# A change to a kernel

A Trainium2 kernel in raw Bass. Each change is traced through the code before it is run; then its result is given, and at the end why.

## The inputs

From the reference program:

~~~python
kernel_name = 'mk_gnn_resnorm_d4_gnn_r32_eda0b3'
~~~

The reference program's inputs, by name, type and shape:

~~~text
x: float32 [3125, 64]
src: int32 [100000]
dst: int32 [100000]
edge_attr_16: float32 [100000, 16]
edge_attr_64: float32 [100000, 64]
edge_attr_9: float32 [100000, 9]
edge_type_64: int32 [100000]
edge_weight1: float32 [100000, 1]
L0_gnn_W_l: float32 [64, 64]
L0_gnn_b_l: float32 [64]
L0_gnn_W_r: float32 [64, 64]
L0_gnn_b_r: float32 [64]
L0_gnn_W_e: float32 [16, 64]
L0_gnn_att: float32 [4, 16]
L0_gnn_bias: float32 [64]
L0_gnn_gamma: float32 [64]
L0_gnn_beta: float32 [64]
L1_gnn_Wq: float32 [64, 128]
L1_gnn_Cqk: float32 [64, 9, 128]
L1_gnn_Cv: float32 [64, 9, 128]
L1_gnn_k_w1: float32 [64, 64]
L1_gnn_k_b1: float32 [64]
L1_gnn_k_w2: float32 [64, 128]
L1_gnn_k_b2: float32 [128]
L1_gnn_v_w1: float32 [64, 64]
L1_gnn_v_b1: float32 [64]
L1_gnn_v_w2: float32 [64, 128]
L1_gnn_v_b2: float32 [128]
L1_gnn_W_out: float32 [128, 64]
L1_gnn_W_self: float32 [64, 64]
L1_gnn_gamma: float32 [64]
L1_gnn_beta: float32 [64]
L2_gnn_Wq: float32 [64, 64]
L2_gnn_bq: float32 [64]
L2_gnn_Wk: float32 [64, 64]
L2_gnn_bk: float32 [64]
L2_gnn_Wv: float32 [64, 64]
L2_gnn_bv: float32 [64]
L2_gnn_Wo: float32 [64, 64]
L2_gnn_bo: float32 [64]
L2_gnn_Wf: float32 [64, 64]
L2_gnn_bf: float32 [64]
L2_gnn_gamma: float32 [64]
L2_gnn_beta: float32 [64]
L3_gnn_basis: float32 [64, 64, 64]
L3_gnn_comp: float32 [64, 64]
L3_gnn_bias: float32 [64]
L3_gnn_res_w: float32 [64, 64]
L3_gnn_res_b: float32 [64]
L3_gnn_gamma: float32 [64]
L3_gnn_beta: float32 [64]
~~~

## The kernel

This version passes the check below. Parts that the changes do not touch are left out, as marked.

~~~python
import concourse.bass as bass
from concourse import mybir
from contextlib import ExitStack
F32 = mybir.dt.float32
I32 = mybir.dt.int32
BF16 = mybir.dt.bfloat16
F32R = mybir.dt.float32r
U16 = mybir.dt.uint16
ALU = mybir.AluOpType
ACT = mybir.ActivationFunctionType
AX = mybir.AxisListType
NODES, EDGES, D = 3125, 100000, 64
P = 128
K = 25
NP = NODES // K
NPAD = P * K
C = 8
J = 784
NCH = J // C
EPAD = P * J
RELS = 64
# ... lines 22 to 25 left out
ROW = [s + h for s, h in zip(SUMS, HEADS)]
# ... lines 27 to 29 left out
BATCHES = (NCH - PICK_FROM) // 5
def picks(t):
    return 0 if t < PICK_FROM else (2, 1, 2, 1, 2)[(t - PICK_FROM) % 5]
PICKED = [(t, c) for t in range(NCH) for c in range(C - picks(t), C)]
# ... lines 34 to 39 stand in the diff
for _n, _w in (("W_l", 64), ("W_r", 64), ("Wq1", 128), ("W_self", 64), ("k_w1", 64), ("v_w1", 64), ("Wk", 64),
               ("Wv", 64), ("Wq2", 64), ("Wf", 64), ("Wo", 64), ("res_w", 64), ("comp", 64)):
    W_COLS[_n] = (_at, _at + _w)
    _at += _w
W_ALL = _at
V_NAMES = ["b_l", "b_r", "zero_q0", "zero_q1", "zero_s", "bk", "bv", "bq", "bf", "att", "bias0", "gamma0", "beta0",
# ... lines 46 to 52 stand in the diff
        scratch[name] = nc.dram_tensor(name, shape, dt, kind="Internal").ap()
        return scratch[name]
    xl_tab, xr_tab = dram("xl_tab", [NPAD, 64]), dram("xr_tab", [NPAD, 64])
    x1_tab, q1_tab = dram("x1_tab", [NPAD, 128]), dram("q1_tab", [NPAD, 128])
    kv_tab, q2_tab = dram("kv_tab", [NPAD, 128]), dram("q2_tab", [NPAD, 64])
    rel_tab = dram("rel_tab", [NPAD * RELS, 64])
# ... lines 59 to 64 stand in the diff
    uses = {}
    def unique(name):
        uses[name] = uses.get(name, 0) + 1
        return name if uses[name] == 1 else f"{name}_{uses[name]}"
    top = ExitStack()
    with top:
        def sb(name, shape, dt=F32, ctx=top):
            return ctx.enter_context(nc.sbuf_tensor(unique(name), shape, dt))
        X = sb("X", [P, K, D])
# ... lines 74 to 79 left out
        IDENT = sb("IDENT", [P, P])
# ... lines 81 to 84 left out
        END_AT = sb("END_AT", [P, K], I32)
        START_AT = sb("START_AT", [P, K], I32)
        FIRST_DST = sb("FIRST_DST", [P, 1], I32)
        CARRY_AT = sb("CARRY_AT", [P, 1], I32)
        PASS = sb("PASS", [P, 1])
        SC = [sb(f"SC{b}", [P, max(ROW), 1 + C]) for b in range(2)]
        parked = top.enter_context(nc.semaphore("parked"))
        open_semaphores = []
        def end_phase():
            nc.clear_and_free_semaphores(list(open_semaphores))
            open_semaphores.clear()
            nc.all_engine_barrier()
        def phase_semaphore(name):
            sem = nc.alloc_semaphore(unique(name))
# ... lines 99 to 106 left out
        class Steps:
            def __init__(self, eng, sem, base=0):
                self.eng, self.sem, self.base, self.n = eng, sem, base, 0
            def do(self, ins):
                ins.then_inc(self.sem, 1)
                self.n += 1
                return ins
            def wait(self, back=0):
                self.eng.wait_ge(self.sem, self.base + (self.n - back))
# ... lines 116 to 129 left out
        def wait(eng, sem, value):
            if not isinstance(value, int) or value > 0:
                eng.wait_ge(sem, value)
                if eng is nc.sync and not isinstance(value, int):
                    eng.sem_inc(parked, 1)
# ... lines 135 to 150 left out
        with ExitStack() as ctx:
            def s(name):
                return phase_semaphore(name)
# ... lines 154 to 161 left out
            AT_SEG = sb("AT_SEG", [P, KT], I32, ctx)
# ... lines 163 to 174 left out
            with nc.Block() as block:
# ... lines 176 to 207 left out
                def _(pool):
# ... lines 209 to 212 left out
                    nc.gpsimd.affine_select(out=IDENT[:, :], in_=IDENT[:, :], compare_op=ALU.not_equal, fill=1.0,
                                            base=0, pattern=[[-1, P]], channel_multiplier=1).then_inc(consts, 1)
                    nc.gpsimd.memset(ZERO[:, :], 0.0).then_inc(zeroed, 1)
                    for l in range(4):
                        at = sum(ROW[:l])
                        nc.gpsimd.memset(NULL[:, at:at + SUMS[l]], 0.0).then_inc(nulled, 1)
                        nc.gpsimd.memset(NULL[:, at + SUMS[l]:at + ROW[l]], NEG).then_inc(nulled, 1)
                    for part, (k0, k1) in enumerate(PARTS):
                        pool.wait_ge(seg_known, min(part, len(SEARCH) - 1) + 1)
                        for k in range(k0, k1):
                            pool.indirect_dma_start(
                                out=GS[:, k, :], out_offset=None, in_=segments,
                                in_offset=bass.IndirectOffsetOnAxis(ap=AT_SEG[:, k:k + 1], axis=0),
# ... lines 226 to 286 left out
                def _(pe):
                    pe.wait_ge(diagonal, 1)
                    nc.tensor.matmul(FB[:, 0:SEGS], ONES[:, :], FD[:, :, :].rearrange("p q c -> p (q c)"),
                                     start=True, stop=True).then_inc(firsts_out, 1)
                    pe.wait_ge(loaded, 64)
                    nc.tensor.transpose(PR[0][0:64, 0:64], wcol("res_w"), IDENT[0:64, 0:64]).then_inc(tposed, 1)
                    nc.tensor.transpose(PR[1][0:64, 0:64], wcol("comp"), IDENT[0:64, 0:64]).then_inc(tposed, 1)
        def project(weights, n_out, biases, tables, keep, spread_at=None, spread_tab=spread, width=64, relations=None, pieces=None):
            per = 512 // n_out
            units = [(k, min(per, K - k)) for k in range(0, K, per)]
            with ExitStack() as ctx:
                def s(name):
                    return phase_semaphore(name)
# ... lines 300 to 302 left out
                if doubles:
                    XD = sb("XD", [P, K * D, 2], F32, ctx)
                    doubled = s("doubled")
# ... lines 306 to 312 left out
                if pieces is not None:
# ... lines 314 to 316 left out
                    numbered, kv_high, kv_rest, kv_middle, kv_low = (s("numbered"), s("kv_high"), s("kv_rest"),
# ... lines 318 to 321 left out
                with nc.Block() as block:
# ... lines 323 to 351 left out
                    def _(act):
                        for g, (k0, m) in enumerate(GROUPS):
                            act.wait_ge(t_done, g + 1)
                            nc.scalar.activation(XT[:, k0 * P:(k0 + m) * P], PT[g % 2][0:64, 0:m * P], ACT.Copy)\
                              .then_inc(t_copied, 1)
                        if pieces is not None:
                            act.wait_ge(m_copied, len(units))
                            nc.scalar.activation(KV3[:, :, 0, :], TAB[:, :, 0:128], ACT.Copy).then_inc(kv_high, 1)
                        if relations is not None:
                            for g in range(8):
                                if pieces is not None and g == 1:
                                    act.wait_ge(kv_rest, 1)
                                    nc.scalar.activation(KV3[:, :, 1, :], REST[:, :, :], ACT.Copy).then_inc(kv_middle, 1)
                                act.wait_ge(rel_w, g + 1)
                                nc.scalar.activation(whi_all[:, :, 8 * g:8 * g + 8],
                                                     PW[g % 2][:, :].rearrange("i (o r) -> i r o", o=8), ACT.Copy)\
                                  .then_inc(rel_hi, 1)
                    @block.vector
                    def _(v):
                        if doubles:
                            nc.vector.tensor_copy(XD[:, :, :], X[:, :, :].rearrange("p k f -> p (k f)").unsqueeze(2)
                                                  .to_broadcast([P, K * D, 2])).then_inc(doubled, 1)
                        for u, (k0, m) in enumerate(units):
                            v.wait_ge(m_done, u + 1)
                            nc.vector.tensor_tensor(
                                TAB[:, k0:k0 + m, :],
                                PO[u % 4][:, 0:m * n_out].rearrange("p (k n) -> p k n", k=m),
                                biases.unsqueeze(1).to_broadcast([P, m, n_out]), ALU.add).then_inc(m_copied, 1)
# ... lines 380 to 383 left out
                        if pieces is not None:
                            v.wait_ge(numbered, 1)
                            nc.vector.tensor_copy(NODE_F[:, :], NODE[:, :])\
                              .then_inc(numbered, 1)
# ... lines 388 to 402 left out
                    def _(pool):
                        if pieces is not None:
                            nc.gpsimd.iota(NODE[:, :], [[1, K]], base=0, channel_multiplier=K).then_inc(numbered, 1)
                        if spread_at is not None:
                            pool.wait_ge(spread_zeroed, 16 * BLANKS)
                            for k in range(K):
                                pool.wait_ge(m_copied, k // per + 1)
                                pool.indirect_dma_start(
                                    out=spread_tab, in_=TAB[:, k, spread_at:spread_at + width], in_offset=None,
                                    out_offset=bass.IndirectOffsetOnAxis(ap=START_AT[:, k:k + 1], axis=0),
                                    bounds_check=EPAD - 1, oob_is_err=False).then_inc(scattered, 16)
                            pool.wait_ge(scattered, 16 * K)
                    @block.sync
                    def _(sp):
                        for tab in doubles:
                            sp.wait_ge(doubled, 1)
                            sp.dma_start(tab.rearrange("(p k) f -> p (k f)", k=K),
                                         XD[:, :, :].rearrange("p n a -> p (n a)")).then_inc(stored, 16)
                        if relations is not None:
                            for a in range(2):
                                sp.dma_start(BASIS[:, 64 * a:64 * a + 64, :], basis).then_inc(basis_in, 16)
                        made = [(tab, at, width) for tab, at, width in tables if at is not None]
                        k0 = 0
                        for ready in (len(units) // 2, len(units)):
                            sp.wait_ge(m_copied, ready)
                            k1 = min(ready * per, K)
                            for tab, at, width in made:
                                sp.dma_start(tab.rearrange("(p k) f -> p k f", k=K)[:, k0:k1, :],
                                             TAB[:, k0:k1, at:at + width]).then_inc(stored, 16)
# ... lines 432 to 438 stand in the diff
                XT = sb("XT", [64, NPAD], F32, ctx)
                XT2 = sb("XT2", [P, NPAD], F32R, ctx)
                XX = sb("XX", [P, K, 2, 64], F32, ctx)
                YS = [sb(f"YS{b}", [P, RELS * 64], F32, ctx) for b in range(2)]
                PT = [ctx.enter_context(nc.psum_tensor(unique(f"PT{b}"), [P, 512], F32)) for b in range(2)]
                PO = [ctx.enter_context(nc.psum_tensor(unique(f"PO{b}"), [P, 512], F32)) for b in range(6)]
                first_doubled, doubled = s("first_doubled"), s("doubled")
                t_done, t_copied, t_high, t_split = s("t_done"), s("t_copied"), s("t_high"), s("t_split")
# ... lines 447 to 452 stand in the diff
                with nc.Block() as block:
                    @block.gpsimd
                    def _(pool):
# ... lines 456 to 461 stand in the diff
                            k0, m = GROUPS[g]
                            if g == 0:
                                pe.wait_ge(first_doubled, 2)
                            else:
                                pe.wait_ge(doubled, 2 * g)
                            if g >= 2:
                                pe.wait_ge(t_split, g - 1)
                                pe.wait_ge(t_copied, g - 1)
                            for c in range(m):
                                last = nc.tensor.transpose(
                                    PT[g % 2][:, c * P:(c + 1) * P],
                                    XX[:, k0 + c, :, :].rearrange("p a f -> p (a f)"), IDENT[:, :])
                            last.then_inc(t_done, 1)
# ... lines 475 to 520 left out
                    def _(v):
# ... lines 522 to 527 left out
                        for a in range(2):
                            nc.vector.tensor_copy(XX[:, 0:4, a, :], X[:, 0:4, :]).then_inc(first_doubled, 1)
# ... lines 530 to 540 left out
                        for r in range(4):
                            m = min(8 * r + 8, K) - 8 * r
                            v.wait_ge(res_done, r + 1)
                            nc.vector.tensor_tensor(
                                KEEP[:, 8 * r:8 * r + m, :], PT[r % 2][:, 0:m * 64].rearrange("p (k n) -> p k n", k=m),
                                vec("res_b").unsqueeze(1).to_broadcast([P, m, 64]), ALU.add).then_inc(res_copied, 1)
                        v.wait_ge(res_copied, 4)
                        nc.vector.tensor_scalar(KEEP[:, :, :], KEEP[:, :, :], 0.0, None, ALU.max)\
# ... lines 549 to 554 stand in the diff
                            sp.dma_start(rel_v[k, :, :], YS[k % 2][:, :]).then_inc(stored[k % 2], 16)
                        sp.wait_ge(stored[0], 16 * ((K + 1) // 2))
                        sp.wait_ge(stored[1], 16 * (K // 2))
        def row_view(tab, t):
            return tab.rearrange("(p j) f -> p j f", j=J)[:, bass.ds(t * C, C), :]
        def before(n, b):
            return n - (1 - b)
        class Edges:
            def __init__(self, ctx, layer, tables, indices, deep=2):
# ... lines 564 to 600 left out
                self.rows_in = [[self.sem(f"rows{g}_in{d}") for d in range(deep)] for g in range(len(tables))]
                self.ready, self.a_steps, self.b_steps = self.sem("ready"), self.sem("a_steps"), self.sem("b_steps")
                self.args_ready, self.exps_ready = self.sem("args_ready"), self.sem("exps_ready")
                self.decays_ready, self.scanned = self.sem("decays_ready"), self.sem("scanned")
# ... lines 605 to 624 left out
            def sem(self, name):
                return phase_semaphore(name)
            def pair(self, name, shape, dt=F32):
                return [sb(f"{name}{b}", shape, dt, self.ctx) for b in range(2)]
            def several(self, name, shape, dt=F32):
                return [sb(f"{name}{d}", shape, dt, self.ctx) for d in range(self.deep)]
            def place(self, t, n, b):
                return (b, n) if self.deep == 2 else (t % self.deep, t // self.deep)
# ... lines 633 to 635 left out
            def bank(self, name):
                return self.ctx.enter_context(nc.psum_tensor(unique(name), [P, 512], F32))
# ... lines 638 to 648 left out
            def first_rows(self, pool, table):
                pool.indirect_dma_start(out=self.FIRST[:, :], out_offset=None, in_=table,
                                        in_offset=bass.IndirectOffsetOnAxis(ap=FIRST_DST[:, 0:1], axis=0))\
# ... lines 652 to 657 left out
            def turn(self, act, t, n, b, first):
# ... lines 659 to 693 left out
            def gathers(self, pool):
                def step(t, n, b, first, last):
# ... lines 696 to 702 left out
                    for c in range(C):
                        for g, (tab, _, which) in enumerate(self.tables):
                            pool.indirect_dma_start(
                                out=self.G[g][b][:, c, :], out_offset=None, in_=tab,
                                in_offset=bass.IndirectOffsetOnAxis(ap=self.IDX[which][b][:, c:c + 1], axis=0),
# ... lines 708 to 716 left out
            def gather(self, pool, t, columns, index, freed):
                d = t % self.deep
                wait(pool, freed, t + 1 - self.deep)
                tab = self.tables[0][0]
                for c in range(columns):
                    at = t * C + c
                    pool.indirect_dma_start(
                        out=self.G[0][d][:, c, :], out_offset=None, in_=tab,
                        in_offset=bass.IndirectOffsetOnAxis(ap=index[:, at:at + 1], axis=0),
                    ).then_inc(self.rows_in[0][d], 16)
# ... lines 727 to 743 left out
            def sums(self, v, t, n, b, first, rows, weight=None):
# ... lines 745 to 749 left out
                if weight is None:
                    w = self.EX[b][:, 1, :, :].unsqueeze(2).to_broadcast([P, H, CH, C])
                    ins = nc.vector.tensor_tensor(
# ... lines 753 to 908 left out
                    def _(pool):
                        e.first_rows(pool, xr_tab)
                        wait(pool, src_in, 16)
                        for t in range(NCH):
                            e.gather(pool, t, C, SRC, e.weighted)
# ... lines 914 to 1048 left out
        def edges_2(src_ap, src8_ap, KV3, NODE_F):
            with ExitStack() as ctx:
                e = Edges(ctx, 2, [(kv_tab, 128, "src")], {}, 4)
                N = slice(0, NP)
                SRC = sb("SRC", [P, J], I32, ctx)
                SRC8, ID16 = e.pair("SRC8", [P, 8 * P], I32), e.pair("ID16", [P, 8 * P], U16)
                HOT = sb("HOT", [P, K, 8 * P], BF16, ctx)
                FIFTHS = [range(5 * q, 5 * q + 5) for q in range(5)]
                TURNED = sb("TURNED", [P, 8 * P], F32, ctx)
                PICK, BACK = (ctx.enter_context(nc.psum_tensor(unique(name), [P, 8 * P], F32)) for name in ("PICK", "BACK"))
                src_in, narrowed, compared = e.sem("src_in"), e.sem("narrowed"), e.sem("compared")
                src8_in = [e.sem(f"src8_in{b}") for b in range(2)]
                read, taken, turned_back, placed = e.sem("read"), e.sem("taken"), e.sem("turned_back"), e.sem("placed")
                with nc.Block() as block:
# ... lines 1063 to 1081 left out
                    def _(pool):
                        e.first_rows(pool, q2_tab)
                        wait(pool, src_in, 16)
                        for t in range(NCH):
                            e.gather(pool, t, C - picks(t), SRC, e.scanned)
                    @block.tensor
                    def _(pe):
                        def pick(i, q):
# ... lines 1090 to 1092 left out
                            for k in FIFTHS[q]:
                                for piece in range(3):
                                    for half in range(2):
                                        edges_ = slice(512 * half, 512 * half + 512)
                                        ins = nc.tensor.matmul(PICK[:, edges_], KV3[N, k, piece, :], HOT[N, k, edges_],
# ... lines 1098 to 1100 left out
                        def turn_back(i):
                            wait(pe, taken, i + 1)
                            wait(pe, placed, 5 * i)
                            for q in range(8):
                                ins = nc.tensor.transpose(BACK[:, q * P:(q + 1) * P], TURNED[:, q * P:(q + 1) * P],
                                                          IDENT[:, :])
                            ins.then_inc(turned_back, 1)
# ... lines 1108 to 1116 left out
                    def _(act):
                        def narrow(i):
                            wait(act, src8_in[i % 2], (i // 2 + 1) * 16)
                            wait(act, compared, 5 * (i - 1))
                            nc.scalar.activation(ID16[i % 2][:, :], SRC8[i % 2][:, :], ACT.Copy).then_inc(narrowed, 1)
                        def take(i):
                            wait(act, read, 5 * i + 5)
                            wait(act, turned_back, i)
                            nc.scalar.activation(TURNED[:, :], PICK[:, :], ACT.Copy).then_inc(taken, 1)
                        def place(t):
                            at, m = PICK_AT[t] % 8, picks(t)
                            wait(act, turned_back, PICK_AT[t] // 8 + 1)
                            wait(act, e.scanned, t - 3)
                            nc.scalar.activation(e.G[0][t % 4][:, C - m:C, :],
                                                 BACK[:, at * P:(at + m) * P].rearrange("p (c f) -> p c f", c=m),
                                                 ACT.Copy).then_inc(placed, 1)
# ... lines 1133 to 1149 left out
                    def _(v):
                        def compare(at, ks):
                            i, q = divmod(at, 5)
                            if i < BATCHES:
                                wait(v, narrowed, i + 1)
                                wait(v, read, 5 * (i - 1) + q + 1)
                                for k in ks:
                                    ins = nc.vector.tensor_scalar(HOT[N, k, :], ID16[i % 2][N, :], NODE_F[N, k:k + 1],
                                                                  None, ALU.is_equal)
                                if k == FIFTHS[q][-1]:
                                    ins.then_inc(compared, 1)
# ... lines 1161 to 1164 left out
                        def scores(t, n, b, first):
                            st = Steps(v, e.a_steps, t * 2)
                            d = t % 4
                            wait(v, e.rows_in[0][d], ROWS_AT[t] * 16)
                            if picks(t):
                                wait(v, placed, t - PICK_FROM + 1)
# ... lines 1171 to 1173 left out
                            st.then(nc.vector.tensor_reduce(e.LG[:, :, 0:C].rearrange("p h j -> p j h"),
                                                            e.T1[:, :, :].rearrange("p j (h c) -> p j h c", c=CH),
                                                            AX.X, ALU.add))
# ... lines 1177 to 1180 left out
                        def step(t, n, b, first, last):
                            fifth = FIFTHS[(t + 2) % 5]
                            e.expand(v, t, n, b, first)
                            scores(t, n, b, first)
                            compare(t + 2, fifth[0:3])
# ... lines 1186 to 1231 stand in the diff
                e = Edges(ctx, 1, [(x1_tab, 128, "src")], {"src": src_ap})
                WKV = e.pair("WKV", [P, C, 256])
                Q = e.pair("Q", [P, C, 128])
                FIRST_Q = sb("FIRST_Q", [P, 128], F32, ctx)
                SRC = sb("SRC", [P, J], I32, ctx)
                SAME_HERE = e.pair("SAME_HERE", [P, C])
                SHB, XF = e.pair("SHB", [P, 4, C * P]), e.pair("XF", [P, 4, C * P])
                SH_LAST, LAST = sb("SH_LAST", [P, C * P], F32, ctx), sb("LAST", [P, C * P], F32, ctx)
                RW = e.pair("RW", [P, C, 256])
# ... lines 1241 to 1248 left out
                turned, made = e.sem("turned"), e.sem("made")
# ... lines 1250 to 1254 left out
                src_in, flagged, broken = e.sem("src_in"), e.sem("flagged"), e.sem("broken")
# ... lines 1256 to 1258 left out
                with nc.Block() as block:
                    @block.sync
                    def _(sp):
                        sp.dma_start(SRC[:, :], src_ap).then_inc(src_in, 16)
                        sp.dma_start(CF[:, :, :], cfix[0:4 * P, :].rearrange("(k p) n -> p k n", p=P))\
                          .then_inc(w_in, 16)
                        sp.dma_start(CF_LAST, cfix[4 * P:5 * P, :]).then_inc(w_in, 16)
                        def step(t, n, b, first, last):
                            if not first:
                                wait(sp, made, t * 2 - 2)
                            if t == 1:
                                wait(sp, e.rows_in[0][0], 16 * C)
# ... lines 1271 to 1278 left out
                            if not first:
                                wait(sp, made, t * 2 - 1)
                            sp.dma_start(SH_LAST[:, :], ea9t[bass.ds(t, 1), 0, 4 * C * P:5 * C * P]
                                         .to_broadcast([P, C * P])).then_inc(last_in, 16)
# ... lines 1283 to 1287 left out
                    def _(pool):
                        pool.indirect_dma_start(out=FIRST_Q[:, :], out_offset=None, in_=q1_tab,
                                                in_offset=bass.IndirectOffsetOnAxis(ap=FIRST_DST[:, 0:1], axis=0))\
                            .then_inc(first_q_in, 16)
                        wait(pool, src_in, 16)
# ... lines 1293 to 1296 left out
                        def messages(t, n, b):
                            wait(pool, e.exps_ready, t + 1)
                            wait(pool, col_used, t * 2 + 2)
                            wait(pool, e.scanned, t)
# ... lines 1301 to 1308 left out
                        def step(t, n, b, first, last):
                            wait(pool, turned, t - 1)
                            for col in range(C):
# ... lines 1312 to 1316 left out
                                at = t * C + col
                                pool.indirect_dma_start(
                                    out=e.G[0][b][:, col, :], out_offset=None, in_=x1_tab,
                                    in_offset=bass.IndirectOffsetOnAxis(ap=SRC[:, at:at + 1], axis=0),
# ... lines 1321 to 1326 left out
                    def _(pe):
                        wait(pe, w_in, 32)
                        wait(pe, cf_lo, 1)
                        def turn(t, n, b, first):
                            wait(pe, e.rows_in[0][b], (n + 1) * (16 * C))
                            if not first:
                                wait(pe, made, t * 2)
                            for c in range(C):
                                last = nc.tensor.transpose(
                                    XT[:, c * P:(c + 1) * P],
                                    e.G[0][b][:, c, :], IDENT[:, :])
                            last.then_inc(turned, 1)
# ... lines 1339 to 1556 left out
        def finish_layer(layer):
# ... lines 1558 to 1563 left out
            with ExitStack() as ctx:
                def s(name):
                    return phase_semaphore(name)
                def bank(name):
                    return ctx.enter_context(nc.psum_tensor(unique(name), [P, 512], F32))
# ... lines 1569 to 1590 left out
                MERGES = GROUPS if project_agg else GROUPS[0:5] + [(20, 5)]
# ... lines 1592 to 1603 left out
                N = slice(0, NP)
# ... lines 1605 to 1609 left out
                with nc.Block() as block:
                    @block.gpsimd
                    def _(pool):
                        carry_at = 6 if layer == 1 else 4
                        for k in range(K):
                            if k == carry_at:
                                pool.wait_ge(carry_nulled[layer], 16 * NULL_PARTS[layer])
                                pool.wait_ge(c_row, groups)
                                pool.indirect_dma_start(
                                    out=tab, in_=CROW[:, :], in_offset=None,
                                    out_offset=bass.IndirectOffsetOnAxis(ap=CARRY_AT[:, 0:1], axis=0),
                                    bounds_check=NPAD - 1, oob_is_err=False).then_inc(carried, 16)
                            pool.indirect_dma_start(
                                out=GN[:, k, :], out_offset=None, in_=scan_tabs[layer],
                                in_offset=bass.IndirectOffsetOnAxis(ap=END_AT[:, k:k + 1], axis=0),
                            ).then_inc(rows_in[min(k // 4, LAST)], 16)
                    @block.sync
                    def _(sp):
                        sp.wait_ge(carried, 16)
                        sp.dma_start(GC[:, :, :], tab.rearrange("(p k) f -> p k f", k=K)).then_inc(carry_in, 16)
                        if layer == 0:
                            null_carries(sp, 1, 0)
                        if layer == 1:
                            null_carries(sp, 2, 0)
                            null_carries(sp, 3, 0)
                        if layer == 3:
                            sp.wait_ge(done, 1)
                            sp.dma_start(out.rearrange("(p k) f -> p k f", k=K), X[N, :, :]).then_inc(stored, 16)
                            sp.wait_ge(stored, 16)
# ... lines 1639 to 1737 left out
                    def _(v):
# ... lines 1739 to 1873 left out
                        for g, (k0, m) in enumerate(MERGES):
                            if layer < 2:
                                for ahead in ([0, 1] if g == 0 else [g + 1] if g < AHEAD else [g] if g > AHEAD else []):
                                    v.wait_ge(rows_in[ahead], 16 * MERGES[ahead][1])
                                    arguments(ahead)
                            else:
                                v.wait_ge(rows_in[g], 16 * m)
# ... lines 1881 to 1889 left out
                        if batch_norm:
# ... lines 1891 to 1917 left out
                            tt(X[N, :, :], SQ[N, :, :], rs, ALU.mult).then_inc(done, 1)
# ... lines 1919 to 1933 left out
        rel_weights = ExitStack()
        WHI = sb("WHI", [P, RELS, 64], F32R, rel_weights)
        WLO = sb("WLO", [P, RELS, 64], F32R, rel_weights)
        layer_2 = ExitStack()
        KV3 = sb("KV3", [P, K, 3, 128], BF16, layer_2)
        NODE_F = sb("NODE_F", [P, K], F32, layer_2)
        project(wcol("Wk", "Wf"), 256, vec("bk", 4), [(kv_tab, 0, 128), (q2_tab, 128, 64)], 192,
                128, relations=(WHI, WLO), pieces=(KV3, NODE_F))
        end_phase()
        edges_2(src, src8, KV3, NODE_F)
        layer_2.close()
# ... lines 1945 to 1954 stand in the diff
_VECS = ["L0_gnn_b_l", "L0_gnn_b_r", None, None, None, "L2_gnn_bk", "L2_gnn_bv", "L2_gnn_bq", "L2_gnn_bf",
         "L0_gnn_att", "L0_gnn_bias", "L0_gnn_gamma", "L0_gnn_beta", "L1_gnn_gamma", "L1_gnn_beta", "L2_gnn_bo",
         "L2_gnn_gamma", "L2_gnn_beta", "L3_gnn_bias", "L3_gnn_res_b", "L3_gnn_gamma", "L3_gnn_beta"]
def kernel(**inputs):
    import numpy as np
    import concourse.bacc as bacc
    from concourse.bass_utils import run_bass_kernel_spmd
    a = {k: np.asarray(v) for k, v in inputs.items()}
    f32 = np.float32
    def padded(v, rows):
        return np.concatenate([v, np.zeros((rows - v.shape[0],) + v.shape[1:], v.dtype)])
# ... lines 1966 to 1968 left out
    w64 = np.concatenate([a["L0_gnn_W_l"], a["L0_gnn_W_r"], a["L1_gnn_Wq"], a["L1_gnn_W_self"], a["L1_gnn_k_w1"],
                          a["L1_gnn_v_w1"], a["L2_gnn_Wk"], a["L2_gnn_Wv"], a["L2_gnn_Wq"], a["L2_gnn_Wf"],
                          a["L2_gnn_Wo"], a["L3_gnn_res_w"], a["L3_gnn_comp"]], axis=1)
    we8 = np.zeros((C, 16, C, D), f32)
    for c in range(C):
        we8[c, :, c, :] = a["L0_gnn_W_e"]
    w2 = np.zeros((P, 256), f32)
    w2[0:64, 0:128], w2[64:128, 128:256] = a["L1_gnn_k_w2"], a["L1_gnn_v_w2"]
    arrays = {
        "x": padded(a["x"], NPAD),
        "dst_shifted": np.concatenate([np.full(1, -1, np.int32), dst, np.full(EPAD - EDGES + J, NODES, np.int32)]),
        "src": padded(a["src"].astype(np.int32), EPAD).reshape(P, J),
        "ea16t": padded(a["edge_attr_16"], EPAD).reshape(P, NCH, C, 16).transpose(1, 2, 3, 0).reshape(NCH, P, P),
        "ea64t": padded(a["edge_attr_64"], EPAD).reshape(P, NCH, C // 2, 2, 64).transpose(1, 3, 4, 2, 0)
                 .reshape(NCH, P, 4 * P),
        "ea9t": padded(np.concatenate([a["edge_attr_9"], np.zeros((EDGES, 1), f32)], axis=1), EPAD)
                .reshape(P, NCH, C, 5, 2).transpose(1, 4, 3, 2, 0).reshape(NCH, 2, 5 * C * P),
        "etype": padded(a["edge_type_64"].astype(np.int32), EPAD).reshape(P, J),
# ... lines 1987 to 1992 stand in the diff
                .reshape(SH, 64, 256)),
        "w1": np.concatenate([np.concatenate([a["L1_gnn_k_w1"], a["L1_gnn_v_w1"]], axis=1)] * 2),
        "w2": w2,
        "b1": np.concatenate([a["L1_gnn_k_b1"], a["L1_gnn_v_b1"]]).reshape(P, 1),
        "b2": np.concatenate([a["L1_gnn_k_b2"], a["L1_gnn_v_b2"]]).reshape(1, 256),
        "wout": a["L1_gnn_W_out"],
        "vecs": np.concatenate([np.zeros(64, f32) if n is None else a[n].reshape(64) for n in _VECS])
                .reshape(1, V_ALL),
        "basis": a["L3_gnn_basis"],
# ... lines 2002 to 2009 left out
    graph_kernel(nc, out=out, **args)
    r = run_bass_kernel_spmd(nc, [arrays], core_ids=[0])
    return r.results[0]["out"]
~~~

## The check

Each version is built for the chip and then run in the instruction-level simulator with its race detector on. The run must end, and the outputs must be finite and agree with the reference within bounds. A version can fail by a data race, a semaphore race, a deadlock, NaN or inf, wrong values, a read of memory that it has not written, or a refusal by the build. The simulator fills memory that was never written with NaN and refuses most reads of bytes that still belong to an earlier tile.

## Change 1, to the kernel above

~~~diff
--- before.py
+++ after.py
@@ -34,6 +34,23 @@
 PICK_AT = [sum(picks(q) for q in range(t)) for t in range(NCH)]
 ROWS_AT = [sum(C - picks(q) for q in range(t % 4, t + 1, 4)) for t in range(NCH)]
 assert len(PICKED) == 8 * BATCHES
+BATCHES3 = 13
+MASKS = RELS // 4
+MASKED_CHUNKS = 88
+MASKS_AT = [BATCHES3 * MASKS * min(t, MASKED_CHUNKS) // MASKED_CHUNKS for t in range(NCH + 1)]
+LAST_MASK = [max(t for t in range(NCH) if MASKS_AT[t] < MASKS * (i + 1)) for i in range(BATCHES3)]
+def columns_made():
+    made, left = [0] * NCH, 0
+    for t in range(NCH):
+        left += 8 * LAST_MASK.count(t - 3)
+        made[t] = min(left, 2 if left > 8 or left > NCH - 1 - t else 1)
+        left -= made[t]
+    return made
+MADE_IN = columns_made()
+MADE_COLS = [(t, c) for t in range(NCH) for c in range(C - MADE_IN[t], C)]
+MADE_AT = [sum(MADE_IN[:t]) for t in range(NCH + 1)]
+ROWS3_AT = [sum(C - MADE_IN[q] for q in range(t % 4, t + 1, 4)) for t in range(NCH)]
+assert len(MADE_COLS) == 8 * BATCHES3
 assert NP * K == NODES and NCH % 2 == 0 and EPAD >= EDGES
 W_COLS = {}
 _at = 0
@@ -46,7 +63,7 @@
            "gamma1", "beta1", "bo", "gamma2", "beta2", "bias3", "res_b", "gamma3", "beta3"]
 V_AT = {n: i * 64 for i, n in enumerate(V_NAMES)}
 V_ALL = 64 * len(V_NAMES)
-def graph_kernel(nc, x, dst_shifted, src, ea16t, ea64t, ea9t, etype, ew, src8, w64, we8, cfix, w1, w2, b1, b2, wout, vecs, basis,
+def graph_kernel(nc, x, dst_shifted, src, ea16t, ea64t, ea9t, etype, ew, src8, type8, w64, we8, cfix, w1, w2, b1, b2, wout, vecs, basis,
                  out):
     scratch = {}
     def dram(name, shape, dt=F32):
@@ -59,6 +76,7 @@
     scan_tabs = [dram(f"scan{l}", [EPAD, ROW[l]]) for l in range(4)]
     carry_tabs = [dram(f"carry{l}", [NPAD, ROW[l]]) for l in range(4)]
     relidx = dram("relidx", [P, J], I32)
+    x3_tab = dram("x3_tab", [NPAD, 64])
     spread = dram("spread", [EPAD, 64])
     spread_q = dram("spread_q", [EPAD, 128])
     wkv_tab = dram("wkv_tab", [EPAD, 256])
@@ -432,7 +450,7 @@
                             k0 = k1
                         sp.wait_ge(stored, 16 * (len(doubles) + 2 * len(made)))
                         sp.wait_ge(spread_zeroed, 16 * BLANKS)
-        def project_relations(WHI, WLO):
+        def project_relations(WHI, WLO, SRC_X, XG, xg_in):
             with ExitStack() as ctx:
                 def s(name):
                     return phase_semaphore(name)
@@ -447,6 +465,7 @@
                 m_done, act_copied, dve_copied = s("m_done"), s("act_copied"), s("dve_copied")
                 stored = [s("stored0"), s("stored1")]
                 res_done, res_copied = s("res_done"), s("res_copied")
+                src_in, x_stored = s("src_in"), s("x_stored")
                 rel_v = rel_tab.rearrange("(p k r) f -> k p (r f)", k=K, r=RELS)
                 whi, wlo = (w[:, :, :].rearrange("i r o -> i (r o)") for w in (WHI, WLO))
                 TURN_AT = {4 * g + 2: g + 2 for g in range(len(GROUPS) - 2)}
@@ -456,6 +475,14 @@
                         for k0, m in GROUPS[1:]:
                             nc.gpsimd.tensor_copy(XX[:, k0:k0 + m, 0, :], X[:, k0:k0 + m, :]).then_inc(doubled, 1)
                             nc.gpsimd.tensor_copy(XX[:, k0:k0 + m, 1, :], X[:, k0:k0 + m, :]).then_inc(doubled, 1)
+                        pool.wait_ge(src_in, 16)
+                        pool.wait_ge(x_stored, 16)
+                        for j, (t, c) in enumerate(MADE_COLS):
+                            at = t * C + c
+                            pool.indirect_dma_start(
+                                out=XG[:, j, :], out_offset=None, in_=x3_tab,
+                                in_offset=bass.IndirectOffsetOnAxis(ap=SRC_X[:, at:at + 1], axis=0),
+                            ).then_inc(xg_in, 16)
                     @block.tensor
                     def _(pe):
                         def turn(g):
@@ -549,6 +576,8 @@
                           .then_inc(res_copied, 1)
                     @block.sync
                     def _(sp):
+                        sp.dma_start(x3_tab.rearrange("(p k) f -> p k f", k=K), X[:, :, :]).then_inc(x_stored, 16)
+                        sp.dma_start(SRC_X[:, :], src).then_inc(src_in, 16)
                         for k in range(K):
                             sp.wait_ge(act_copied, 4 * k + 4)
                             sp.wait_ge(dve_copied, 4 * k + 4)
@@ -1186,46 +1215,168 @@
                             e.sums(v, t, n, b, first, e.G[0][t % 4][:, :, 64:128])
                             compare(t + 2, fifth[3:5])
                         all_chunks(step)
-        def edges_3():
+        def edges_3(WHI, WLO, XG, xg_in):
             with ExitStack() as ctx:
                 e = Edges(ctx, 3, [(rel_tab, 64, "rel")], {}, 4)
                 REL, rel_in = sb("REL", [P, J], I32, ctx), e.sem("rel_in")
-                EW_IN = sb("EW_IN", [P, J], F32, ctx)
-                EW = ctx.enter_context(nc.psum_tensor(unique("EW"), [P, 1024], F32))
-                ew_in, ew_turned = e.sem("ew_in"), e.sem("ew_turned")
+                EW, ew_in = sb("EW", [P, J], F32, ctx), e.sem("ew_in")
+                W2 = sb("W2", [P, MASKS, 2, 64], F32, ctx)
+                TWO = sb("TWO", [P, 64], F32, ctx)
+                CODE_OF, CODE_OF_F = sb("CODE_OF", [P, MASKS], I32, ctx), sb("CODE_OF_F", [P, MASKS], F32, ctx)
+                TYPE8 = e.pair("TYPE8", [P, 8 * P], I32)
+                UPPER, CODE = e.pair("UPPER", [P, 8 * P]), e.pair("CODE", [P, 8 * P])
+                X8 = e.pair("X8", [P, 8 * P])
+                XM = [sb(f"XM{m}", [P, 8 * P], F32, ctx) for m in range(4)]
+                TURNED = sb("TURNED", [P, 8 * P], F32, ctx)
+                XT8, MADE = (ctx.enter_context(nc.psum_tensor(unique(name), [P, 1024], F32)) for name in ("XT8", "MADE"))
+                BACK = [e.bank(f"BACK{b}") for b in range(2)]
+                type8_in = [e.sem(f"type8_in{b}") for b in range(2)]
+                numbered, weights_made, halved, coded = (e.sem("numbered"), e.sem("weights_made"), e.sem("halved"),
+                                                         e.sem("coded"))
+                x_turned, x_copied = e.sem("x_turned"), e.sem("x_copied")
+                masked, used, taken = e.sem("masked"), e.sem("used"), e.sem("taken")
+                turned_back, placed = e.sem("turned_back"), e.sem("placed")
                 with nc.Block() as block:
                     @block.sync
                     def _(sp):
+                        def load_types(i):
+                            wait(sp, coded, i - 1)
+                            sp.dma_start(TYPE8[i % 2][:, :], type8[i:i + 1, :].to_broadcast([P, 8 * P]))\
+                              .then_inc(type8_in[i % 2], 16)
                         sp.dma_start(REL[:, :], relidx).then_inc(rel_in, 16)
-                        sp.dma_start(EW_IN[:, :], ew).then_inc(ew_in, 16)
+                        sp.dma_start(EW[:, :], ew).then_inc(ew_in, 16)
+                        load_types(0)
+                        load_types(1)
                         for t in range(NCH):
+                            for i in range(2, BATCHES3):
+                                if t == LAST_MASK[i - 2] + 1:
+                                    load_types(i)
                             e.send_rows(sp, t)
                         e.drain_stores(sp)
                     @block.gpsimd
                     def _(pool):
+                        nc.gpsimd.iota(CODE_OF[:, :], [[2, MASKS]], base=0, channel_multiplier=0).then_inc(numbered, 1)
                         wait(pool, rel_in, 16)
                         for t in range(NCH):
-                            e.gather(pool, t, C, REL, e.scanned)
+                            e.gather(pool, t, C - MADE_IN[t], REL, e.scanned)
+                    @block.tensor
+                    def _(pe):
+                        def turn(i):
+                            wait(pe, x_copied, i)
+                            for q in range(8):
+                                ins = nc.tensor.transpose(
+                                    XT8[:, q * P:(q + 1) * P],
+                                    XG[:, 8 * i + q, :].unsqueeze(1).to_broadcast([P, 2, 64]), IDENT[:, :])
+                            ins.then_inc(x_turned, 1)
+                        def multiply(i, c):
+                            wait(pe, masked, MASKS * i + c + 1)
+                            for h in range(2):
+                                ins = nc.tensor.matmul(MADE[:, h * 512:(h + 1) * 512],
+                                                       W2[:, c, :, :].rearrange("p b f -> p (b f)"),
+                                                       XM[c % 4][:, h * 512:(h + 1) * 512], start=(c == 0),
+                                                       stop=(c == MASKS - 1))
+                            ins.then_inc(used, 1)
+                        def turn_back(i):
+                            wait(pe, taken, i + 1)
+                            wait(pe, placed, 8 * (i - 1))
+                            for q in range(8):
+                                ins = nc.tensor.matmul(BACK[i % 2][:, q * 64:(q + 1) * 64], TURNED[:, q * P:(q + 1) * P],
+                                                       TWO[:, :], start=True, stop=True)
+                            ins.then_inc(turned_back, 1)
+                        wait(pe, xg_in, 16 * 8 * BATCHES3)
+                        turn(0)
+                        wait(pe, weights_made, 4)
+                        for i in range(BATCHES3):
+                            if i >= 1:
+                                turn_back(i - 1)
+                            for c in range(MASKS):
+                                multiply(i, c)
+                                if c == 1 and i + 1 < BATCHES3:
+                                    turn(i + 1)
+                        turn_back(BATCHES3 - 1)
                     @block.scalar
                     def _(act):
+                        def copy_rows(i):
+                            wait(act, x_turned, i + 1)
+                            wait(act, masked, MASKS * (i - 1))
+                            nc.scalar.activation(X8[i % 2][:, :], XT8[:, :], ACT.Copy).then_inc(x_copied, 1)
+                        def place(t):
+                            for j in range(MADE_AT[t], MADE_AT[t + 1]):
+                                wait(act, turned_back, j // 8 + 1)
+                                wait(act, e.scanned, t - 3)
+                                nc.scalar.activation(e.G[0][t % 4][:, MADE_COLS[j][1], :],
+                                                     BACK[j // 8 % 2][:, j % 8 * 64:(j % 8 + 1) * 64], ACT.Copy)\
+                                  .then_inc(placed, 1)
+                        copy_rows(0)
                         wait(act, e.ready, e.N_READY)
                         def step(t, n, b, first, last):
                             e.factors(act, t, n, b, first)
+                            for i in range(1, BATCHES3):
+                                if t == (LAST_MASK[i - 2] if i >= 2 else -1) + 3:
+                                    copy_rows(i)
+                            if t + 1 < NCH:
+                                place(t + 1)
                             e.store_rows(act, t, n, b, t < 4)
                         all_chunks(step)
                     @block.vector
                     def _(v):
                         e.constants(nc.vector)
+                        wait(v, numbered, 1)
+                        for a in range(2):
+                            rows = slice(64 * a, 64 * a + 64)
+                            nc.vector.tensor_scalar(CODE_OF_F[rows, :], CODE_OF[rows, :], float(a), None, ALU.add)\
+                              .then_inc(numbered, 1)
+                            nc.vector.tensor_copy(TWO[rows, :], IDENT[rows, 64 * a:64 * a + 64]).then_inc(weights_made, 1)
+                        def make_weights():
+                            for a in range(2):
+                                rows = slice(64 * a, 64 * a + 64)
+                                half = lambda w: w[rows, :, :].rearrange("p (b c a) f -> p c b a f", b=2, a=2)[:, :, :, a, :]
+                                nc.vector.tensor_tensor(W2[rows, :, :, :], half(WHI).bitcast(F32), half(WLO).bitcast(F32),
+                                                        ALU.add).then_inc(weights_made, 1)
+                        def read_types(i):
+                            wait(v, type8_in[i % 2], (i // 2 + 1) * 16)
+                            wait(v, taken, i - 1)
+                            nc.vector.tensor_scalar(UPPER[i % 2][:, :], TYPE8[i % 2][:, :], 32.0, None, ALU.is_ge)\
+                              .then_inc(halved, 1)
+                            wait(v, masked, MASKS * (i - 1))
+                            wait(v, halved, i + 1)
+                            nc.vector.scalar_tensor_tensor(out=CODE[i % 2][:, :], in0=UPPER[i % 2][:, :], scalar=-32.0,
+                                                           in1=TYPE8[i % 2][:, :], op0=ALU.mult, op1=ALU.add)\
+                              .then_inc(coded, 1)
+                        def mask(j):
+                            i, c = divmod(j, MASKS)
+                            wait(v, coded, i + 1)
+                            wait(v, x_copied, i + 1)
+                            wait(v, used, j - 3)
+                            nc.vector.scalar_tensor_tensor(out=XM[c % 4][:, :], in0=CODE[i % 2][:, :],
+                                                           scalar=CODE_OF_F[:, c:c + 1], in1=X8[i % 2][:, :],
+                                                           op0=ALU.is_equal, op1=ALU.mult).then_inc(masked, 1)
+                        def take(i):
+                            wait(v, used, MASKS * (i + 1))
+                            wait(v, turned_back, i)
+                            nc.vector.scalar_tensor_tensor(out=TURNED[:, :], in0=UPPER[i % 2][:, :],
+                                                           scalar=CODE_OF_F[:, 0:1], in1=MADE[:, :],
+                                                           op0=ALU.is_equal, op1=ALU.mult).then_inc(taken, 1)
+                        wait(v, numbered, 3)
+                        read_types(0)
+                        read_types(1)
                         wait(v, e.ready, e.N_READY)
                         wait(v, ew_in, 16)
-                        for a in (0, 512):
-                            nc.vector.tensor_copy(EW[:, a:min(a + 512, J)], EW_IN[:, a:min(a + 512, J)])\
-                              .then_inc(ew_turned, 1)
-                        wait(v, ew_turned, 2)
                         def step(t, n, b, first, last):
-                            d, m = e.place(t, n, b)
-                            wait(v, e.rows_in[0][d], (m + 1) * (16 * C))
+                            d = t % 4
+                            wait(v, e.rows_in[0][d], ROWS3_AT[t] * 16)
+                            if MADE_IN[t]:
+                                wait(v, placed, MADE_AT[t + 1])
                             e.sums(v, t, n, b, first, e.G[0][d][:, :, :], EW[:, bass.ds(t * C, C)])
+                            if t == 0:
+                                make_weights()
+                            for i in range(BATCHES3):
+                                if t == LAST_MASK[i] + 1:
+                                    take(i)
+                                    if i + 2 < BATCHES3:
+                                        read_types(i + 2)
+                            for j in range(MASKS_AT[t], MASKS_AT[t + 1]):
+                                mask(j)
                         all_chunks(step)
         def edges_1(src_ap):
             with ExitStack() as ctx:
@@ -1945,10 +2096,13 @@
         end_phase()
         finish_layer(2)
         end_phase()
-        project_relations(WHI, WLO)
+        SRC_X = sb("SRC_X", [P, J], I32, rel_weights)
+        XG = sb("XG", [P, 8 * BATCHES3, 64], F32, rel_weights)
+        xg_in = top.enter_context(nc.semaphore("xg_in"))
+        project_relations(WHI, WLO, SRC_X, XG, xg_in)
+        end_phase()
+        edges_3(WHI, WLO, XG, xg_in)
         rel_weights.close()
-        end_phase()
-        edges_3()
         end_phase()
         finish_layer(3)
         end_phase()
@@ -1987,6 +2141,8 @@
         "ew": padded(a["edge_weight1"], EPAD).reshape(P, J),
         "src8": np.stack([padded(a["src"].astype(np.int32), EPAD).reshape(P, J)[:, t * C + c] for t, c in PICKED])
                 .reshape(BATCHES, 8 * P),
+        "type8": np.stack([padded(a["edge_type_64"].astype(np.int32), EPAD).reshape(P, J)[:, t * C + c]
+                           for t, c in MADE_COLS]).reshape(BATCHES3, 8 * P),
         "w64": w64,
         "we8": we8.reshape(P, C * D),
         "cfix": paired(np.concatenate([a["L1_gnn_Cqk"].transpose(1, 0, 2), a["L1_gnn_Cv"].transpose(1, 0, 2)], axis=2)
~~~

### Trace

1. Hunks in order.
 - Constants: BATCHES3=13, MASKS=16, MASKS_AT, LAST_MASK, MADE_IN, MADE_COLS, MADE_AT, ROWS3_AT.
 - Signature: `type8` is added. DRAM: `x3_tab`.
 - project_relations: SP stores X to x3_tab and loads SRC_X; Pool issues 104 gathers into XG, counted by `xg_in`.
 - edges_3: EW moves from PSUM to SBUF. New SBUF W2, TWO, CODE_OF(_F), TYPE8, UPPER, CODE, X8, XM[4], TURNED; PSUM XT8 (2 banks), MADE (2), BACK (2); new PE work and new semaphores.
 - Call site: SRC_X, XG and xg_in are created, and `rel_weights.close()` moves after edges_3.
 - Host: the `type8` array.

2. Constants. NCH=98 and MASKS_AT[t]=floor(208·min(t,88)/88). LAST_MASK is 6, 13, 20, 27, 33, 40, 47, 54, 60, 67, 74, 81, 87, so eight columns become available at t=9, 16, 23, 30, 36, 43, 50, 57, 63, 70, 77, 84, 90. Run by hand: t=9..15 make one each (left 1); t=16 sees 9 and makes 2. At t=63 left is 11, then 9, then 7. At t=90 left is 11→9, t=91 →7, t=92 (7>5) →5, t=93 (5>4) →3, then one each at 94, 95 and 96. The total is 104, so the assert holds.

3. Arithmetic. `CODE_OF` holds 0,2,..,30, and half a adds a, giving code 2c+a. UPPER is r≥32 and CODE is r−32·UPPER. The rearrange `(b c a)` gives relation 32b+2c+a at W2[64a+i, c, b, f], so MADE row 64b+f holds the message of relation 32b+code. `take` compares UPPER with CODE_OF_F[:,0], which is b on half b, and zeroes the wrong half. TWO is two stacked identities, so the matmul adds the halves and gives edges by 64. For r=37: UPPER 1, CODE 5, c=2, a=1, b=1, and 32+4+1=37. Values match x[src] times W_r, provided WHI and WLO repeat on both halves. The printed `BASIS[:, 64 * a:64 * a + 64, :]` loads both halves; the WLO writes are left out.

4. Gather into XG. Pool waits `src_in` 16 and `x_stored` 16, each from one DMA, so index and table have landed. Node p·K+k is row `(p k)` of x3_tab. X is complete after finish_layer(2) and its barrier. The gathers are first read in the next phase: is anything then unordered? `xg_in` is made with `nc.semaphore` on `top`, not `phase_semaphore`, so end_phase does not clear it. PE waits 16·8·13=1664, exactly 104·16, before its first read. SRC_X and XG are released only after edges_3. Closed by `wait(pe, xg_in, 16 * 8 * BATCHES3)`.

5. Rows of G. Gather fills columns 0..C−m−1 and `place` fills C−m..C−1 of slot t%4. Both wait for scanned ≥ t−3, so the previous tenant t−4 is finished. ROWS3_AT counts the gathered columns of every fourth chunk, and the next gather on that semaphore follows a scan that waited for the former count. Vector also waits `placed` at MADE_AT[t+1]. For t=16: MADE_AT[16]=7, MADE_AT[17]=9, and j=7 and 8 go to columns 6 and 7, matching MADE_COLS.

6. XM and MADE. Mask j uses slot j%4 and waits used ≥ j−3, so j−4 has been multiplied. `multiply` waits masked 16i+c+1 and increments once after both halves. `take(i)` waits used 16(i+1). Before `multiply(i+1, 0)` overwrites MADE, PE runs `turn_back(i)`, which waits taken i+1. The two 512-column groups are in separate banks, with start only at c=0. The PSUM page of the Trainium skill says start clears a whole bank's written bits; BACK shares one bank among eight groups, but each is a single complete matmul, so nothing is lost.

7. XT8, X8, BACK and TURNED. `turn(i)` waits x_copied i before rewriting XT8. `copy_rows(i)` waits masked 16(i−1), so X8[i%2] has no reader from batch i−2. `turn_back(i)` waits placed 8(i−1), so BACK[i%2] has been read out before PE writes its bank. `take(i)` waits turned_back i before overwriting TURNED. Each engine pair on a bank is ordered, so no collision appears.

8. Types. `load_types(i)` waits coded i−1, which follows both reads of batch i−2. `read_types(i)` waits taken i−1 for UPPER and masked 16(i−1) for CODE; `halved` i+1 orders UPPER before the second op. The first pair, i=0 and 1, meets skipped waits. `numbered` reaches 1 from Pool, and Vector's two increments follow that wait, so value 3 is unambiguous.

9. Can the cycle lock? At t=0 Vector makes weights, then masks 0 and 1; PE has weights_made 4, multiplies both, and runs turn(1); ACT's copy_rows(1) comes at step 2. Middle: Vector step 27 issues masks 63, 64 and 65 before take(3) in step 28. Mask 65 needs used 62, which does not need take(3). In step 28 read_types(5) needs SP's load at t=28, after send_rows(27); ACT's place(28) needs only batch 2, taken at step 21.
 copy_rows(5) at ACT step 30 needs turn(5), after mask 65, issued at Vector step 27, and turn_back(3) from step 28. Last: take(12) in step 88; turn_back(12) needs placed 88, batches up to 10, done well before; batch 12 is first placed for chunk 91 or later, by ACT step 90. No cycle among the printed lines; send_rows, store_rows and factors bodies are left out.

10. Legality. scalar_tensor_tensor in `take` has one PSUM tensor input, MADE, within the PSUM page's one-input rule; its other input and pointer are SBUF from partition 0. W2's add has inputs both starting at partition 0 or both at 64, so same quadrant, three free dims as in `sums`. Same-size bitcast is sound. EW now in SBUF is read by Vector beside G, both from partition 0. `turn` gives transpose a `[P, 2, 64]` input with step 0 in the middle dim: a legal element step along a partition, 128 columns in all. Whether the builder checks the rank of that operand is not shown; the Trainium skill does not say.

11. Space and first writes. edges_3 adds six PSUM banks in place of two; what Edges takes for layer 3 is left out. SBUF grows by about 127 KiB of named buffers, the kept 32 KiB of weights included; top's full size cannot be formed. Every new buffer has a writer before its first read: TWO and W2 through weights_made 4, X8 through x_copied, TYPE8 through type8_in. X covers all 128 partitions from the padded load, as far as shown.

12. Weighing. No ordering gap, count error or index error survived. The residual doubts are the broadcast transpose operand and the unseen space total, neither shown to fail. The riskiest new access is PE reading XG across a phase boundary, closed by the wait for 1664 on an uncleared semaphore. The forecast is that the version passes.

Verdict before the run: it passes the check (chance of passing: 77 in 100).

### Result

The version was refused by the build.

~~~text
AssertionError: matmul: the stationary operand (lhsT) lowers to [[6656, 128], [0, 2], [1, 64]], which must be a [K, M] pattern with exactly one free dimension (got 3 dims including the partition dim); slice or rearrange lhsT so its free dims merge (the compiler back end: "RHS AP can only have one free dimension")
  line 2104, in graph_kernel: edges_3(WHI, WLO, XG, xg_in)
  line 1262, in edges_3: @block.tensor
  line 1287, in _: turn(0)
  line 1267, in turn: ins = nc.tensor.transpose(
~~~

## Trying a fix

The message rejects the stationary operand of a matmul with pattern [[6656, 128], [0, 2], [1, 64]]. XG holds 104 rows of 64, hence the partition step 6656 over 128 partitions; `unsqueeze(1).to_broadcast([P, 2, 64])` supplies [0, 2] before [1, 64]. Steps 0 and 1 cannot merge, so two free dimensions remain where one is allowed. The traceback reaches this through `turn(0)`, a line that the change added. A repair must put each transposed row on partitions 0 to 63 and again on 64 to 127. Two transposes of the plain [P, 64] slice do that through the output's start partition. Doubling XG itself would take another 26 KiB per partition. W2 viewed as "p (b f)" is contiguous, and the TURNED slice has one free dimension, so neither repeats the slip.

~~~diff
--- before.py
+++ after.py
@@ -1265,7 +1265,8 @@
                             wait(pe, x_copied, i)
                             for q in range(8):
-                                ins = nc.tensor.transpose(
-                                    XT8[:, q * P:(q + 1) * P],
-                                    XG[:, 8 * i + q, :].unsqueeze(1).to_broadcast([P, 2, 64]), IDENT[:, :])
+                                for a in range(2):
+                                    ins = nc.tensor.transpose(
+                                        XT8[64 * a:64 * a + 64, q * P:(q + 1) * P],
+                                        XG[:, 8 * i + q, :], IDENT[:, :])
                             ins.then_inc(x_turned, 1)
                         def multiply(i, c):
~~~

Each stationary operand becomes [[6656, 128], [1, 64]], and sixteen transposes fill all 128 partitions of XT8. The one increment stays on the last transpose, so no count changes and no memory is added. The new risk is the output at partition 64, a column tile that the printed kernel uses nowhere else. Because the build stopped here, a later operand refusal or a race could still be hidden. Passing remains more likely than not. Chance of passing: 72 in 100.

The patched version was refused by the build.

~~~text
DOES NOT COMPILE: (Matmult: I-36167)Source Kernel "kernel:"File "kernel.py",line 1268 [INTERNAL_ERROR] [NCC_IBIR151] PSUM partition on transpose matrix multiplication outputs must be 0, got partition 64 instead!
[cut]
~~~

### A second try, on top of the first

The first fault is gone: the stationary slice with one free dimension was accepted, but the patch fell short at its output. The new message, which is cut, names kernel line 1268 and says that the PSUM partition of a transpose output must be 0, not 64. The first try's `for a in range(2)` gives `XT8[64 * a:64 * a + 64, ...]`, so a = 1 starts at 64. The upper rows must still be made; this try makes them without transpose mode. A plain matmul does it: XG[:, 8 * i + q, :] transposed times IDENT is the same 64 by 128 block, and the Trainium skill's TensorE page lets an ordinary output's start partition choose the column tile. Each matmul is a complete group with start and stop, as in `turn_back`. No other printed transpose output starts off partition 0.

~~~diff
--- before.py
+++ after.py
@@ -1266,7 +1266,7 @@
                             for q in range(8):
                                 for a in range(2):
-                                    ins = nc.tensor.transpose(
+                                    ins = nc.tensor.matmul(
                                         XT8[64 * a:64 * a + 64, q * P:(q + 1) * P],
-                                        XG[:, 8 * i + q, :], IDENT[:, :])
+                                        XG[:, 8 * i + q, :], IDENT[:, :], start=True, stop=True)
                             ins.then_inc(x_turned, 1)
                         def multiply(i, c):
~~~

The refusal names transpose outputs only, and the patched instruction is an ordinary matmul of 64 columns on a 64-partition column tile. Start clears written bits, not finished data, so neighbouring blocks in a bank survive. Counts and space stay as they were. The risks are an fp32 product with the identity that is rounded rather than passed through, an unseen rule on column tiles, and a fault in the simulator not yet reached. Passing is more likely than not. Chance of passing: 74 in 100.

The patched version passed the check.

The run confirms that an ordinary fp32 matmul against `IDENT` may write `XT8` from partition 64 and that the values stay within bounds, though the patched version was not run on a chip. It does not show that the product equals the transpose bit for bit. The patch cures the fault and keeps the change, its waits and its space. It gives up transpose mode, and each batch takes sixteen instructions in place of eight. Doubling the rows in SBUF before one transpose, as `XX` does, is another place to mend.

## Why change 1 failed

Two rules decide, and both come from the build's messages. Outside the DoubleRow modes, a stationary operand may have exactly one free dimension once the free dims that can merge have merged. The doubled input was the stationary operand because a transpose is `out = in.T @ identity`, as the TensorE page of the Trainium skill gives it.

The second rule, as the message puts it for this float32 transpose, is that the output must start at PSUM partition 0. The first try's upper half broke it. It does not bind an ordinary fp32 matmul.

Before the change neither rule was touched: `project_relations` doubles its rows in memory, in `XX`, and makes one transpose of the full width from partition 0.

On a chip. The build refuses this version, so no program exists and nothing reaches a chip.

On a chip. The build refuses this version, so no program exists and nothing reaches a chip.

The trace in hindsight. Step 10 went wrong. It named the operand, called the step 0 "a legal element step along a partition, 128 columns in all", and left a rank check as "not shown". It then let an open question count towards a pass. A legal element step for an operand in general was taken to be legal for the stationary operand.

The printed code hints at the limit. In `project_relations` the same doubling is made in memory: `XX` is filled for a = 0 and 1, and the transpose takes `.rearrange("p a f -> p (a f)")`. The new `multiply` likewise merges `W2[:, c, :, :]` with `"p b f -> p (b f)"`. Of the new stationary operands, the one in `turn` alone keeps two free dims.

Step 11's growth of "about 127 KiB" is also off. The new named buffers, `EW` and the two kept weight tensors included, total 127,488 bytes, which is 124.5 KiB. `EW` replaces `EW_IN` of the same size, so the growth is 124,352 bytes, about 121.4 KiB.

To carry over. When a change passes a broadcast, sliced or rearranged view as the input of `nc.tensor.transpose` or as a matmul's lhsT, write out its [step, count] pairs and check that the free dims merge into one; a step-0 dim in front of a longer run does not. Check too that a transpose's output starts at PSUM partition 0.
